# A change to a kernel

A Trainium2 kernel in Tile. Each change is traced through the code before it is run; then its result is given, and at the end why.

## The inputs

The reference program's inputs, by name, type and shape:

~~~text
x: float32 [32, 512, 640]
ctx_2048: float32 [32, 77, 1024]
L0_xattn_to_q_w: float32 [640, 640]
L0_xattn_to_k_w: float32 [1024, 640]
L0_xattn_to_v_w: float32 [1024, 640]
L0_xattn_to_k_object_w: float32 [1024, 640]
L0_xattn_to_v_object_w: float32 [1024, 640]
L0_xattn_to_k_others_w: float32 [1024, 640]
L0_xattn_to_v_others_w: float32 [1024, 640]
L0_xattn_to_k_ip_w: float32 [1024, 640]
L0_xattn_to_v_ip_w: float32 [1024, 640]
L0_xattn_to_out_w: float32 [640, 640]
L0_xattn_to_out_b: float32 [640]
~~~

## The kernel

This version passes the check below.

~~~python
import math
from contextlib import ExitStack
import concourse.bass as bass
import concourse.tile as tile
from concourse import mybir
from concourse.masks import make_identity
from concourse._compat import with_exitstack
F32 = mybir.dt.float32
FPR = mybir.dt.float32r
AF = mybir.ActivationFunctionType
ALU = mybir.AluOpType
AX = mybir.AxisListType
PSUM = bass.MemoryType.PSUM
DRAM = bass.MemoryType.DRAM
P = 128
B, S, C, CA = 32, 512, 640, 1024
NK = 77
H, D = 20, 32
G, J = 5, 4
KC = CA // P
NB = 8
NT = NB * NK
NSC = B // NB
HALF = NT // 2
GK = J * NK
VB = 12
VG = 2 * VB * D
def raw(ap):
    return ap.bitcast(F32)
@with_exitstack
def xattn_kernel(ctx: ExitStack, tc: tile.TileContext, xT, ctxT, wq, wk, wv, wo, bo, out):
    nc = tc.nc
    scale = 1.0 / math.sqrt(D)
    const = ctx.enter_context(tc.tile_pool(name="const", bufs=1))
    dram = ctx.enter_context(tc.tile_pool(name="dram", bufs=1, space=DRAM))
    dram_q = ctx.enter_context(tc.tile_pool(name="dram_q", bufs=3, space=DRAM))
    nc.scalar.preload_act_table_set("natural_log_exp_and_others")
    ident = const.tile([P, P], F32, name="ident")
    make_identity(nc, ident)
    bias = const.tile([P, G], F32, name="bias")
    nc.sync.dma_start(bias, bo)
    kt_d = dram.tile([B, 2, D, H * NK], F32, name="kt_d")
    v_d = dram.tile([B * NK, G, VG], F32, name="v_d")
    wqh = [const.tile([P, C], FPR, name=f"wqh{k}") for k in range(G)]
    wql = [const.tile([P, C], FPR, name=f"wql{k}") for k in range(G)]
    def split_weight(stage, src, hi, lo, name="w_raw"):
        r = stage.tile([P, C], F32, name=name)
        nc.sync.dma_start(r, src)
        nc.scalar.copy(hi, r)
        nc.vector.tensor_tensor(lo, r, raw(hi), ALU.subtract)
    with tc.tile_pool(name="wkv", bufs=1) as wkv, tc.tile_pool(
        name="stage", bufs=2
    ) as stage, tc.tile_pool(name="cx", bufs=12) as cx, tc.tile_pool(
        name="kv", bufs=2
    ) as kv, tc.tile_pool(name="ps_k", bufs=3, space=PSUM) as ps_k, tc.tile_pool(
        name="ps_v", bufs=3, space=PSUM
    ) as ps_v:
        wkh = [wkv.tile([P, C], FPR, name=f"wkh{k}") for k in range(KC)]
        wkl = [wkv.tile([P, C], FPR, name=f"wkl{k}") for k in range(KC)]
        wvh = [wkv.tile([P, C], FPR, name=f"wvh{k}") for k in range(KC)]
        wvl = [wkv.tile([P, C], FPR, name=f"wvl{k}") for k in range(KC)]
        vgs = ((0, 3), (3, G))
        vts = [wkv.tile([P, b - a, 2, VB, D], FPR, name=f"vt{a}") for a, b in vgs]
        for t in vts:
            nc.vector.memset(raw(t), 0.0)
            for g in range(t.shape[1]):
                nc.vector.memset(raw(t[:, g, :, 2, :]), 1.0)
                nc.vector.memset(raw(t[:, g, :, 6, :]), 1.0)
        for sc in range(NSC):
            ch, cl = [], []
            for k in range(KC):
                if sc == 0:
                    split_weight(stage, wk[k * P : (k + 1) * P, :], wkh[k], wkl[k])
                r = stage.tile([P, NT], F32, name="c_raw")
                nc.sync.dma_start(r, ctxT[:, k, sc * NT : (sc + 1) * NT])
                h = cx.tile([P, NT], FPR, name="ch")
                nc.scalar.copy(h, r)
                lo = cx.tile([P, NT], FPR, name="cl")
                nc.vector.tensor_tensor(lo, r, raw(h), ALU.subtract)
                ch.append(h)
                cl.append(lo)
            if sc == 0:
                for k in range(KC):
                    split_weight(stage, wv[k * P : (k + 1) * P, :], wvh[k], wvl[k])
            if sc == 1:
                for k in range(G):
                    split_weight(stage, wq[k * P : (k + 1) * P, :], wqh[k], wql[k])
            for m in range(G):
                kt = kv.tile([P, 2, NT], FPR, name="kt")
                ms = slice(m * P, (m + 1) * P)
                for hf in range(2):
                    ps = ps_k.tile([P, HALF], F32, name="ps_kt")
                    ts = slice(hf * HALF, (hf + 1) * HALF)
                    n = 0
                    for k in range(KC):
                        for a, b in ((wkh, ch), (wkh, cl), (wkl, ch)):
                            nc.tensor.matmul(
                                ps, a[k][:, ms], b[k][:, ts], start=n == 0, stop=n == 3 * KC - 1
                            )
                            n += 1
                    nc.scalar.copy(kt[:, 0, ts], ps)
                    nc.vector.tensor_tensor(kt[:, 1, ts], ps, raw(kt[:, 0, ts]), ALU.subtract)
                for j in range(J):
                    hd = m * J + j
                    for c in range(2):
                        nc.sync.dma_start(
                            kt_d[
                                sc * NB : (sc + 1) * NB, c, :, hd * NK : (hd + 1) * NK
                            ].rearrange("b d t -> d b t"),
                            raw(kt[j * D : (j + 1) * D, c, :]).rearrange(
                                "d (b t) -> d b t", b=NB
                            ),
                        )
            t0 = 0
            while t0 < NT:
                rows = min(124, NT - t0)
                for vt, (ga, gb) in zip(vts, vgs):
                    cs = slice(ga * P, gb * P)
                    ps = ps_v.tile([P, 3 * P], F32, name="ps_vt")[:rows, 0 : (gb - ga) * P]
                    n = 0
                    for k in range(KC):
                        for a, b in ((ch, wvh), (ch, wvl), (cl, wvh)):
                            nc.tensor.matmul(
                                ps,
                                a[k][:, t0 : t0 + rows],
                                b[k][:, cs],
                                start=n == 0,
                                stop=n == 3 * KC - 1,
                            )
                            n += 1
                    pv = ps.rearrange("p (g q e d) -> p (g q) e d", q=2, e=2, d=D)
                    v = vt[:rows].rearrange("p g q v d -> p (g q) v d")
                    for e in range(2):
                        hi = v[:, :, 4 * e, :]
                        nc.scalar.copy(hi, pv[:, :, e, :])
                        nc.vector.tensor_tensor(
                            v[:, :, 7 + 3 * e, :], pv[:, :, e, :], raw(hi), ALU.subtract
                        )
                    nc.sync.dma_start(
                        v_d[sc * NT + t0 : sc * NT + t0 + rows, ga:gb, :],
                        raw(vt[:rows]).rearrange("p g q v d -> p g (q v d)"),
                    )
                t0 += rows
    wop = ctx.enter_context(tc.tile_pool(name="wo", bufs=1))
    woh = [wop.tile([P, C], FPR, name=f"woh{k}") for k in range(G)]
    wol = [wop.tile([P, C], FPR, name=f"wol{k}") for k in range(G)]
    kst = [wop.tile([P, H * NK], FPR, name=f"kst{i}") for i in range(2)]
    bd = [wop.tile([P, J, NK], FPR, name=f"bd{g}") for g in range(G)]
    for t in kst:
        nc.vector.memset(raw(t[3 * D : 3 * D + 1, :]), 1.0)
    for t in bd:
        nc.vector.memset(raw(t), 0.0)
    xin = ctx.enter_context(tc.tile_pool(name="xin", bufs=3))
    xsp = ctx.enter_context(tc.tile_pool(name="xsp", bufs=6))
    xrp = ctx.enter_context(tc.tile_pool(name="xrp", bufs=2))
    qnp = ctx.enter_context(tc.tile_pool(name="qnp", bufs=2))
    qsp = ctx.enter_context(tc.tile_pool(name="qsp", bufs=2))
    smp = ctx.enter_context(tc.tile_pool(name="smp", bufs=2))
    pp = ctx.enter_context(tc.tile_pool(name="pp", bufs=2))
    php = ctx.enter_context(tc.tile_pool(name="php", bufs=3))
    vp = ctx.enter_context(tc.tile_pool(name="vp", bufs=3))
    avp = ctx.enter_context(tc.tile_pool(name="avp", bufs=2))
    ohp = ctx.enter_context(tc.tile_pool(name="ohp", bufs=8))
    yp = ctx.enter_context(tc.tile_pool(name="yp", bufs=2))
    ps_q = ctx.enter_context(tc.tile_pool(name="ps_q", bufs=1, space=PSUM))
    ps_o = ctx.enter_context(tc.tile_pool(name="ps_o", bufs=1, space=PSUM))
    ps_m = ctx.enter_context(tc.tile_pool(name="ps_m", bufs=2, space=PSUM))
    ps_s = ctx.enter_context(tc.tile_pool(name="ps_s", bufs=2, space=PSUM))
    ps_a = ctx.enter_context(tc.tile_pool(name="ps_a", bufs=2, space=PSUM))
    NS = B * G
    st = {}
    def load_x(b):
        xs = []
        for k in range(G):
            r = xin.tile([P, C], F32, name="x_raw")[:, 0:S]
            nc.sync.dma_start(r, xT[b, :, k, :])
            h = xsp.tile([P, S], FPR, name="xh")
            nc.vector.tensor_copy(h, r)
            lo = xsp.tile([P, S], FPR, name="xl")
            nc.gpsimd.tensor_tensor(lo, r, raw(h), ALU.subtract)
            xs.append((h, lo))
        st["x", b] = xs
    def load_keys(b):
        t = kst[b % 2]
        for i, c in enumerate((0, 0, 1)):
            nc.sync.dma_start(raw(t[i * D : (i + 1) * D, :]), kt_d[b, c])
    def load_values(s):
        b, g = divmod(s, G)
        t = vp.tile([NK, VG], FPR, name="v")
        nc.sync.dma_start(raw(t), v_d[b * NK : (b + 1) * NK, g, :])
        st["v", s] = t.rearrange("p (q v d) -> p q v d", q=2, d=D)
    def fill_bd(b, g):
        for j in range(J):
            hd = g * J + j
            nc.gpsimd.tensor_copy(
                bd[g][j * D : (j + 1) * D, j, :], raw(kst[b % 2][0:D, hd * NK : (hd + 1) * NK])
            )
    def q_steps(s):
        b, g = divmod(s, G)
        xs = st["x", b]
        q = ps_q.tile([P, S], F32, name="q_ps")
        ms = slice(g * P, (g + 1) * P)
        n = 0
        for k in range(G):
            h, lo = xs[k]
            for a, x in ((wqh, h), (wqh, lo), (wql, h)):
                nc.tensor.matmul(q, a[k][:, ms], x, start=n == 0, stop=n == 3 * G - 1)
                n += 1
                if n < 3 * G:
                    yield
        qn = qnp.tile([P, 2, S], FPR, name="qn")
        nc.scalar.copy(qn[:, 0, :], q)
        nc.vector.tensor_tensor(qn[:, 1, :], q, raw(qn[:, 0, :]), ALU.subtract)
        qd = dram_q.tile([2, J, D, S], F32, name="qd")
        nc.sync.dma_start(qd.rearrange("c j d t -> (j d) c t"), raw(qn))
        st["qn", s] = qn
        st["qd", s] = qd
        yield
    def read_stack(s):
        qd = st.pop(("qd", s))
        qs = qsp.tile([P, J, S], FPR, name="qs")
        for i, c in enumerate((0, 1, 0)):
            nc.sync.dma_start(
                raw(qs[i * D : (i + 1) * D]), qd[c].rearrange("j d t -> d j t")
            )
        st["qs", s] = qs
    def max_step(s, tt):
        if tt == 0:
            st["mx", s] = smp.tile([P, J, J], F32, name="mx")
        mx = st["mx", s]
        qn = st["qn", s]
        ps = ps_m.tile([P, J, NK], F32, name="mx_ps")
        nc.tensor.matmul(
            ps.rearrange("p j t -> p (j t)"),
            qn[:, 0, tt * P : (tt + 1) * P],
            bd[s % G].rearrange("p j t -> p (j t)"),
            start=True,
            stop=True,
        )
        nc.vector.tensor_reduce(mx[:, :, tt], ps, AX.X, ALU.max)
    def max_out(s):
        st.pop(("qn", s))
        mx = st.pop(("mx", s))
        ps = ps_m.tile([J * J, P], F32, name="mx_ps")
        nc.tensor.transpose(ps, mx.rearrange("p j t -> p (j t)"), ident)
        nm = smp.tile([J * J, P], FPR, name="nm")
        nc.scalar.activation(nm, ps, AF.Copy, scale=-1.0)
        nc.sync.dma_start(
            raw(st["qs", s][3 * D : 3 * D + 1]).rearrange("p j (t k) -> p (j t) k", k=P), raw(nm)
        )
    def score_step(s, j):
        b, g = divmod(s, G)
        hd = g * J + j
        ps = ps_s.tile([NK, S], F32, name="s_ps")
        nc.tensor.matmul(
            ps,
            kst[b % 2][0 : 3 * D + 1, hd * NK : (hd + 1) * NK],
            st["qs", s][0 : 3 * D + 1, j, :],
            start=True,
            stop=True,
        )
        p = pp.tile([NK, S], F32, name="p")
        nc.scalar.activation(p, ps, AF.Exp, scale=scale)
        ph = php.tile([NK, S], FPR, name="ph")
        nc.scalar.activation(ph, ps, AF.Exp, scale=scale)
        pl = php.tile([NK, S], FPR, name="pl")
        nc.vector.tensor_tensor(pl, p, raw(ph), ALU.subtract)
        st["p", s, j] = (ph, pl)
        if j == J - 1:
            st.pop(("qs", s))
    def av_step(s, j):
        q, e = divmod(j, 2)
        if j == 0:
            st["num", s] = avp.tile([P, S], F32, name="num")
            st["inv", s] = avp.tile([P, S], F32, name="inv")
        if e == 0:
            st["a", s] = ps_a.tile([P, S], F32, name="a_ps")
        ps = st["a", s]
        ph, pl = st.pop(("p", s, j))
        v = st["v", s][:, q].rearrange("p v d -> p (v d)")
        vh = v[:, 3 * e * D : (3 * e + 4) * D]
        vl = v[:, (7 + 2 * e) * D : (10 + 2 * e) * D]
        nc.tensor.matmul(ps, vh, ph, start=e == 0, stop=False)
        nc.tensor.matmul(ps[0 : 3 * D], vl, ph, start=False, stop=False)
        nc.tensor.matmul(ps, vh, pl, start=False, stop=e == 1)
        if e == 0:
            return
        r = slice(2 * q * D, 2 * (q + 1) * D)
        num, inv = st["num", s], st["inv", s]
        nc.scalar.activation(inv[r], ps[2 * D : 4 * D], AF.Ln)
        nc.scalar.activation(inv[r], inv[r], AF.Exp, scale=-1.0)
        nc.vector.tensor_tensor(num[r], ps[0 : 2 * D], inv[r], ALU.mult)
        del st["a", s]
        if j == J - 1:
            for n in ("num", "inv", "v"):
                del st[n, s]
            oh = ohp.tile([P, S], FPR, name="oh")
            nc.scalar.copy(oh, num)
            ol = ohp.tile([P, S], FPR, name="ol")
            nc.vector.tensor_tensor(ol, num, raw(oh), ALU.subtract)
            st["o", s] = (oh, ol)
    def o_steps(b, m):
        xr = xrp.tile([P, S], F32, name="xr")
        nc.sync.dma_start(xr, xT[b, :, m, :])
        ps = ps_o.tile([P, S], F32, name="o_ps")
        ms = slice(m * P, (m + 1) * P)
        n = 0
        for g in range(G):
            oh, ol = st["o", b * G + g]
            for a, o in ((woh, oh), (woh, ol), (wol, oh)):
                nc.tensor.matmul(ps, a[g][:, ms], o, start=n == 0, stop=n == 3 * G - 1)
                n += 1
                if n < 3 * G:
                    yield
        if m == G - 1:
            for g in range(G):
                del st["o", b * G + g]
        y = yp.tile([P, S], F32, name="y")
        nc.vector.scalar_tensor_tensor(y, ps, bias[:, m : m + 1], xr, ALU.add, ALU.add)
        nc.sync.dma_start(out[b, :, m, :], y)
        yield
    OLAG = 8
    o_plan = {}
    for b in range(B):
        for m, off in enumerate((0, 1, 2, 2, 3)):
            o_plan.setdefault(b * G + OLAG + off, []).append((b, m))
    for k in range(G):
        split_weight(xin, wo[k * P : (k + 1) * P, :], woh[k], wol[k], "x_raw")
    load_x(0)
    load_keys(0)
    for s in range(NS + OLAG + 4):
        b, g = divmod(s, G)
        main = []
        if s < NS:
            main.append(q_steps(s))
        for bm in o_plan.get(s, ()):
            main.append(o_steps(*bm))
        n_main = 3 * G * len(main)
        side = []
        for qt in range(4):
            acts = []
            if qt == 0:
                if 0 <= s - 1 < NS:
                    acts.append(lambda: read_stack(s - 1))
            if 0 <= s - 2 < NS:
                acts.append(lambda qt=qt: score_step(s - 2, qt))
            if qt < 2 and 0 <= s - 1 < NS:
                acts.append(lambda qt=qt: max_step(s - 1, 2 * qt))
                acts.append(lambda qt=qt: max_step(s - 1, 2 * qt + 1))
            if qt == 2 and 0 <= s - 1 < NS:
                acts.append(lambda: max_out(s - 1))
            a = 4 * (s - 2) + qt - 2
            if 0 <= a < 4 * NS:
                acts.append(lambda a=a: av_step(*divmod(a, 4)))
            side.append(acts)
        if s < NS:
            fill_bd(b, g)
            if g == 3 and b + 1 < B:
                load_keys(b + 1)
        if g == 4 and s < NS and b + 1 < B:
            load_x(b + 1)
        if 0 <= s - 1 < NS:
            load_values(s - 1)
        run = (x for gen in main for x in gen)
        done = 0
        for qt in range(4):
            for act in side[qt]:
                act()
            upto = n_main * (qt + 1) // 4
            while done < upto:
                next(run)
                done += 1
        for _ in run:
            pass
_INS = ["xT", "ctxT", "wq", "wk", "wv", "wo", "bo"]
def kernel(**inputs):
    import numpy as _np
    import concourse.bacc as _bacc
    from concourse import mybir as _mybir
    from concourse.bass_utils import run_bass_kernel_spmd as _run
    x = _np.asarray(inputs["x"])
    c = _np.asarray(inputs["ctx_2048"])
    n, s, ch = x.shape
    laid = {
        "xT": x.transpose(0, 2, 1).reshape(n, ch // 128, 128, s).transpose(0, 2, 1, 3),
        "ctxT": c.reshape(-1, c.shape[2]).T.reshape(c.shape[2] // 128, 128, -1).transpose(1, 0, 2),
        "wq": _np.asarray(inputs["L0_xattn_to_q_w"]),
        "wk": _np.asarray(inputs["L0_xattn_to_k_w"]),
        "wv": _np.asarray(inputs["L0_xattn_to_v_w"]),
        "wo": _np.asarray(inputs["L0_xattn_to_out_w"]),
        "bo": _np.asarray(inputs["L0_xattn_to_out_b"]).reshape(-1, 128).T,
    }
    nc = _bacc.Bacc("TRN2", target_bir_lowering=False, num_devices=1)
    arrays, args = {}, []
    for name in _INS:
        a = _np.ascontiguousarray(laid[name])
        arrays[f"in_{name}_dram"] = a
        args.append(
            nc.dram_tensor(
                f"in_{name}_dram", a.shape, _mybir.dt.from_np(a.dtype), kind="ExternalInput"
            ).ap()
        )
    args.append(
        nc.dram_tensor(
            "out_0_dram", (n, 128, ch // 128, s), _mybir.dt.float32, kind="ExternalOutput"
        ).ap()
    )
    with tile.TileContext(nc) as tc:
        xattn_kernel(tc, *args)
    r = _run(nc, [arrays], core_ids=[0])
    got = r.results[0]["out_0_dram"]
    return _np.ascontiguousarray(
        got.transpose(0, 2, 1, 3).reshape(n, ch, s).transpose(0, 2, 1)
    )
~~~

## The check

Each version is built for the chip and then run in the instruction-level simulator with its race detector on. The run must end, and the outputs must be finite and agree with the reference within bounds. A version can fail by a data race, a semaphore race, a deadlock, NaN or inf, wrong values, a read of memory that it has not written, or a refusal by the build. The simulator fills memory that was never written with NaN and refuses most reads of bytes that still belong to an earlier tile. Tile gives a tile its slot at its first write; tiles of one tag take their slots in the order in which the code first writes them, while other ready work may be reordered; a deadlock over slots is found when the kernel is built. The race detector takes semaphore waits and drains, with what follows from them, as order. Queue order serves between TensorE's matmuls and transposes, except in the row-tile case below; on another engine it does not order a compute instruction's write after an earlier compute instruction's read, whatever the distance. It also counts as data races, when nothing orders them, two engines on one PSUM bank and 32-partition quadrant, reads included; two matmuls from different row tiles of one tiling mode into one bank and quadrant; and two Pool instructions in which different Q7 cores both read or both write the same 16 partitions, the cores being counted from each operand's start partition. A wait on an engine's compute instruction covers its earlier compute instructions. Most reads of SBUF or PSUM bytes last written under another tensor's name are refused, padding included.

## Change 1, to the kernel above

~~~diff
--- before.py
+++ after.py
@@ -405,7 +405,7 @@
             "out_0_dram", (n, 128, ch // 128, s), _mybir.dt.float32, kind="ExternalOutput"
         ).ap()
     )
-    with tile.TileContext(nc) as tc:
+    with tile.TileContext(nc, schedule_with_timeline_sim=True) as tc:
         xattn_kernel(tc, *args)
     r = _run(nc, [arrays], core_ids=[0])
     got = r.results[0]["out_0_dram"]
~~~

### Trace

1. The diff has one hunk. `tile.TileContext(nc)` becomes `tile.TileContext(nc, schedule_with_timeline_sim=True)`. No instruction, operand, shape, pool, tag, `bufs`, index or explicit semaphore changes. What may alter is the order in which ready instructions are placed, and so the slot chosen and the waits generated. How the flag acts inside the builder is not printed.

2. Space. Could another order overflow memory? The late PSUM pools sum to `ps_q` 1 + `ps_o` 1 + `ps_m` 2 + `ps_s` 2 + `ps_a` 2 = 8 banks. Each tile fits 2 KiB: `[P, S]` fp32 is 512 x 4 = 2048 bytes. The first phase holds 3 + 3 = 6 banks. These sums follow from `bufs` and shapes, so order does not enter them.

3. Order inside accumulation groups. Can a `start=False` matmul overtake its `start=True` one? In `av_step` with e = 0, `vh, ph` starts over 128 rows, then `vl` adds on `ps[0 : 3 * D]`, then `vh, pl`; e = 1 adds three more. All write one `a_ps` tile, so write-after-write edges keep program order between them. Groups that interleave (`q_ps`, `o_ps`, `a_ps`, `s_ps`, `mx_ps`) occupy separate banks, so no start clears another group's bits. Contractions are 128, 97 and 77 partitions starting at 0, hence one row-tile position.

4. Reused fixed buffers. `kst[b % 2]` is refilled by `load_keys(b + 1)` at s = 5b+3. The last reader of batch b-1 is the score step of tile 5b-1, traced at s = 5b+1, before the refill. For b = 1 the refill is at s = 8 and the reader at s = 6. The edge is write-after-read on one tile, recorded whatever order is chosen. `bd[g]` is rewritten at s+5 after `max_step` reads it at s+1. The fills touch only the diagonal blocks; the rest stays from `nc.vector.memset(raw(t), 0.0)`.

5. DRAM round trips. `kt_d`, `v_d` and `qd` are tiles of DRAM pools, written then read by DMA. Same-queue issue does not order a DMA's read after an earlier DMA's write, but each read is a tracked read of a tracked tile and gets a completion wait. `qd` has its writer at s and its reader at s+1. The transposed row reaches `qs` partition 96 through `max_out`, traced at qt = 2 of s+1, before `score_step` at s+2.

6. Slot order in `ohp`, with 8 bufs for each of `oh` and `ol`. Tile 5b is produced with a = 4·5b+3, at s = 5b+3, qt = 1. Its last reader is `o_steps(b, 4)` at s = 5b+11. Tile 5b+8 is the ninth and is traced at s = 5b+11, qt = 1. There n_main = 30: `q_steps` takes the first 15, so `o_steps` starts at index 15, emitted in qt = 2. The ninth write therefore precedes, in the trace, the reads that free its slot. Is that a cycle?

7. The matmuls with g = 0 of `o_steps(b, 4)` need `oh` of tile 5b, `woh`/`wol`, and the single `o_ps` bank, which `y` of m = 3 frees. None depends on tile 5b+8. So the dependency graph has no cycle; those matmuls are ready work and may move ahead while the scalar copy waits. This does rest on a schedule that lets later work pass a stalled write. A scheduler strictly bound to trace order would stall. That dependence already exists under the default, and the flag's name speaks of timing, not of abandoning reordering. This stays the only residual risk.

8. Other slots. `xsp` holds 6 per tag: five of batch b plus one. `load_x(b + 1)` at s = 5b+4 is traced before that round's `q_steps` matmuls are emitted. With k = 1 onward, `xh` waits for the slot of k = 0 of batch b, freed by the last `q_steps`. Those matmuls need only batch b, so again there is no cycle, but reordering is again used. `x_raw` is held at most three deep and frees once `xl` is made.

9. Unwritten bytes. `vts` are set wholly by memset; score operands stop at `3 * D + 1`, rows that DMA and memset fill. Order cannot expose rows 97 to 127 since nothing reads them.

10. Weighing: operands and dependencies are unchanged, and waits are regenerated for whichever order results. The riskiest place is `ohp` and `xsp`, where slots free only through later-traced reads; `nc.tensor.matmul(ps, a[g][:, ms], o, ...)` has no dependence on the waiting tile and closes it. The forecast is a pass, with a slot deadlock at build as the leading alternative.

Verdict before the run: it passes the check (chance of passing: 77 in 100).

### Result

The version passed the check.

## Why change 1 passed

A near version deadlocked:

~~~text
DeadlockException: Deadlock detected!
Tile xh_3308 (needed by I-3309, InstTensorCopy from kernel.py::178) is waiting for a slot of tag 'xh' (without tag= or offset=, a tile's tag is its name) of pool 'xsp' (bufs=6); all of that tag's slots are held by xh_2988, xh_2994, xh_3000, xh_3006, xh_3012, xh_3302.
If the tiles on a line above must be live at the same time, raise bufs= for their tag or give some of them another tag.
  line 408, in kernel: with tile.TileContext(nc, linearize=True) as tc:
~~~

From that version to this one:

~~~diff
--- before.py
+++ after.py
@@ -406,5 +406,5 @@
         ).ap()
     )
-    with tile.TileContext(nc, linearize=True) as tc:
+    with tile.TileContext(nc, schedule_with_timeline_sim=True) as tc:
         xattn_kernel(tc, *args)
     r = _run(nc, [arrays], core_ids=[0])
~~~

The easiest place to break is `xsp`, with `bufs=6` per tag. At s = 4, and at each later g == 4 with another batch to come, `load_x(b + 1)` is traced before that round's `q_steps` matmuls. Five `xh` tiles belong to batch b and k = 0 of batch b+1 takes the sixth, so k = 1 needs a slot that only those later-traced matmuls free.

The rule, given with the check, is that tiles of one tag are first written in code order while other ready work may be reordered. `nc.tensor.matmul(q, a[k][:, ms], x, ...)` reads only batch b here and does not depend on the waiting tile, so it can go ahead and free the slot.

The near version differs only in `linearize=True`. Its message fits this count: `xh_3308` waits while `xh_2988` to `xh_3012` (five) and `xh_3302` hold all six. Likely the five are batch b and `xh_3302` is k = 0 of the next; the message does not name the batch. If that flag emits in trace order, as its name suggests, the waiting copy comes ahead of the readers that would free its slot.

The pass shows that `schedule_with_timeline_sim=True` found a workable order. How it orders work is not printed. Operands and dependencies are unchanged.

On a chip. No chip run of this version is shown, and a pass in the simulator leaves that open.

The trace in hindsight. The forecast was right. Step 8 decided it: six slots, five of batch b plus one, k = 1 waiting on matmuls that need only batch b. The near version's message shows the same count. Steps 6 and 7 did the same for `ohp`: the ninth tile is traced before the reads that free its slot, and n_main is 30 with `o_steps` starting at index 15.

One slip stands in step 4: `load_keys(b + 1)` refills `kst[(b + 1) % 2]`, not `kst[b % 2]`. The reader and the rounds that the step names are right for that buffer, so its conclusion holds. Step 7's view that the flag "speaks of timing, not of abandoning reordering" was a guess from a name; the pass settles that doubt. Whether `ohp` alone would stall under `linearize=True` was not run.

To carry over. When a change alters only how Tile schedules, list the tags whose next tile is written in the code before the reads that free its slot, and ask whether the new mode still lets those reads go first.
